# A change to a kernel

A Trainium2 kernel in raw Bass. Each change is traced through the code before it is run; then its result is given, and at the end why.

## The inputs

From the reference program:

~~~python
kernel_name = 'mk_conv_seq_d2_conv_nhwc256_r4_bc0e19'
~~~

The reference program's inputs, by name, type and shape:

~~~text
x: float32 [16, 56, 56, 64]
L0_conv_gamma: float32 [64]
L0_conv_beta: float32 [64]
L1_conv_n1_g: float32 [64]
L1_conv_n1_b: float32 [64]
L1_conv_n2_g: float32 [64]
L1_conv_n2_b: float32 [64]
L1_conv_w1: float32 [2, 8, 8, 8]
L1_conv_b1: float32 [2, 8, 8]
L1_conv_w2: float32 [2, 8, 8, 8]
L1_conv_b2: float32 [2, 8, 8]
L1_conv_mw1: float32 [64, 256]
L1_conv_mb1: float32 [256]
L1_conv_mw2: float32 [256, 64]
L1_conv_mb2: float32 [64]
~~~

## The kernel

This version passes the check below. Parts that the changes do not touch are left out, as marked.

~~~python
from contextlib import ExitStack
import numpy as np
import concourse.bass as bass
from concourse import mybir
F32 = mybir.dt.float32
ALU = mybir.AluOpType
ACT = mybir.ActivationFunctionType
AX_X = mybir.AxisListType.X
B, H, W, C = 16, 56, 56, 64
N_TOK = B * H * W
NB = 8
BS = C // NB
HID = 4 * C
KF = H // 2 + 1
PAIRS = B // 2
ROWS = 2 * H
FREE = W * C
WP = W // 2
CH = C // 2
KR = 2 * KF
KHP = (KF + 1) // 2
SPEC = KF * KF
EPS_COV, EPS_LN, LAM = 1e-3, 1e-5, 0.01
QH = HID // 4
SLICES = 7
SW = W // SLICES
S1, S2, L1, L2, INVW, TR, FIN, B_CHUNKS = 0, 8, 16, 24, 32, 40, 56, 64
A_CHUNKS, C_CHUNKS = 14, 42
RING_A, RING_B, RING_C = 2, 4, 2
B_ACT, B_DVE = 40, 24
C_ACT = 35
def b_reader(k):
    if k < L2:
        return "act", k + 1
    if k < INVW:
        return "dve", k - L2 + 1
    if k < TR:
        return "act", 24 + k - INVW + 1
    if k < FIN:
        j = k - TR
        return ("act", 32 + j // 2 + 1) if j % 2 == 0 else ("dve", 8 + j // 2 + 1)
    return "dve", 16 + k - FIN + 1
def c_reader(k):
    if k == 0:
        return "act", 1
    s, j = (k - 1) // 6, (k - 1) % 6
    if s == SLICES - 1:
        return ("act", 1 + 5 * s + j + 1) if j < 4 else ("dve", SLICES)
    return ("act", 1 + 5 * s + j + 1) if j < 5 else ("dve", s + 1)
CONST_COLS = {"f1": 2 * KR, "f2": 4 * KF, "invw": 2 * 224, "invh": ROWS, "mask1": 128, "mask2": 128,
              "halves": 128, "below": C, "ident": 128, "pilot": 128}
PARAM_COLS = {"w1": 256, "w2": 256, "mw1": 4 * 128, "mw2": 4 * 128, "beta": C, "g1": C, "b1": C, "mb2": C,
              "fb2": 256, "gamma": 1, "g2": 1, "b2": 1, "fb1": 2, "mb1": 4}
def offsets(cols):
    at, out = 0, {}
    for name, n in cols.items():
        out[name] = (at, at + n)
        at += n
    return out, at
def build(nc, x, consts, params, out):
    c_at, c_n = offsets(CONST_COLS)
    p_at, p_n = offsets(PARAM_COLS)
    x_v = x.rearrange("(t b) h w c -> t (b h) (w c)", b=2)
    out_v = out.rearrange("(t b) h w c -> t (b h) (w c)", b=2)
    with ExitStack() as ctx:
        def sb(name, shape):
            return ctx.enter_context(nc.sbuf_tensor(name, shape, F32))
        def sem(name):
            return ctx.enter_context(nc.semaphore(name))
        cst = sb("cst", [128, c_n])
        prm = sb("prm", [128, p_n])
        def cc(name, rows=128):
            return cst[0:rows, c_at[name][0]:c_at[name][1]]
        def pp(name, rows=128):
            return prm[0:rows, p_at[name][0]:p_at[name][1]]
        ident = cc("ident")
        wy = sb("wy", [128, 128])
        w1s = sb("w1s", [128, 256])
        w2s = sb("w2s", [128, 256])
        mw1m = sb("mw1m", [128, 512])
        mw1s = sb("mw1s", [128, 512])
        mw2s = sb("mw2s", [128, 512])
        lo = sb("lo", [128, 256])
        hi = sb("hi", [128, 256])
        hbias = sb("hbias", [128, 4])
        negm = sb("negm", [128, 1])
        nhalf = sb("nhalf", [128, W])
        CW = 130
        xin = sb("xin", [ROWS, FREE])
        ybuf = sb("ybuf", [ROWS, FREE])
        hbuf = sb("hbuf", [ROWS, WP * CW])
        rbuf = sb("rbuf", [ROWS, WP * CW])
        fbuf = sb("fbuf", [ROWS, FREE])
        n2 = sb("n2", [ROWS, FREE])
        xT = sb("xT", [128, WP * ROWS])
        u_r = sb("u_r", [128, CH * 2 * KR])
        p_y = sb("p_y", [128, KHP * 256])
        o_g = sb("o_g", [128, FREE])
        n2T = sb("n2T", [128, 4 * ROWS])
        hid = sb("hid", [128, 4, 4 * ROWS])
        oslice = sb("oslice", [ROWS, 2, SW * C])
        clip = sb("clip", [128, 2, 512])
        stats = sb("stats", [ROWS, W, 6])
        small = sb("small", [ROWS, 8, W])
        psum = ctx.enter_context(nc.psum_tensor("psum", [128, 8, 512], F32))
        s_cst, s_prm, s_x0, s_x1 = sem("s_cst"), sem("s_prm"), sem("s_x0"), sem("s_x1")
        s_ones, s_pilot, s_pilot_sb = sem("s_ones"), sem("s_pilot"), sem("s_pilot_sb")
        s_cent, s_gram = sem("s_cent"), sem("s_gram")
        s_dve, s_pe, s_pool = sem("s_dve"), sem("s_pe"), sem("s_pool")
        gram = psum[:, 0, 0:CW]
        pil = psum[:, 1, 0:C]
        row_ps = psum[0:1, 2, 0:C]
        outer_ps = psum[0:C, 3, 0:C]
        mcol_ps = psum[:, 4, 0:1]
        rowk_ps = [psum[0:C, 5 + j, 0:C + 1] for j in range(2)]
        wt_ps = psum[0:C, 7, 0:C]
        hb_ps = psum[:, 4, 8:12]
        pilot = sb("pilot", [128, C])
        gtmp = sb("gtmp", [C, C + 2])
        elim = sb("elim", [C, 2 * C])
        mult = sb("mult", [C, 4])
        rowd = sb("rowd", [1, 4 * C])
        scol = sb("scol", [C, 4])
        ediag = sb("ediag", [C, C])
        DV_COV = 10
        DV_DIAG = DV_COV + 3 * (C - 1) + 2
        DV_W = DV_DIAG + 2
        with nc.Block() as block:
# ... lines 129 to 131 left out
            @block.sync
            def _(sp):
                sp.dma_start(xin[:], x_v[0]).then_inc(s_x0, 16)
                sp.dma_start(cst[:], consts).then_inc(s_cst, 16)
                sp.dma_start(ybuf[:], x_v[1]).then_inc(s_x1, 16)
                sp.dma_start(prm[:], params).then_inc(s_prm, 16)
                with sp.Fori(1, PAIRS // 2) as i:
                    for j in range(2):
                        sp.wait_ge(s_cent, 2 * i - 1 + j)
                        sp.dma_start(xbuf[j][:], x_v[bass.ds(2 * i + j, 1)].rearrange("o p f -> (o p) f")).then_inc(s_x[j], 16)
            @block.gpsimd
            def _(pool):
                for t in cent:
                    nc.gpsimd.memset(t[:].rearrange("p (w k) -> p w k", k=CW)[:, :, 2 * C:CW], 1.0).then_inc(s_ones, 1)
                nc.gpsimd.memset(nhalf[:], -0.5).then_inc(s_ones, 1)
                nc.gpsimd.memset(wy[:], 0.0).then_inc(s_ones, 1)
                nc.gpsimd.memset(o_g[:], 0.0).then_inc(s_ones, 1)
                nc.gpsimd.memset(u_r[:, KR * W:], 0.0).then_inc(s_ones, 1)
                pool.wait_ge(s_dve, DV_DIAG)
                pool.wait_ge(s_ones, 6)
                nc.gpsimd.tensor_tensor(scol[:, 2:3], scol[:, 1:2], nhalf[0:C, 0:1], ALU.pow).then_inc(s_pool, 1)
            @block.vector
            def _(dve):
                count = [0]
                def link(ins, wait=True):
                    ins.then_inc(s_dve, 1)
                    count[0] += 1
                    if wait:
                        dve.wait_ge(s_dve, count[0])
                dve.wait_ge(s_pilot, 1)
                nc.vector.tensor_copy(pilot[:], pil).then_inc(s_pilot_sb, 1)
                dve.wait_ge(s_pilot_sb, 1)
                dve.wait_ge(s_ones, 2)
                def centre(j, x_count, cent_count):
                    dve.wait_ge(s_x[j], x_count)
                    if cent_count is not None:
                        dve.wait_ge(s_gram, cent_count)
                    nc.vector.tensor_tensor(
                        cent[j][:].rearrange("p (w k) -> p w k", k=CW)[:, :, 0:2 * C].rearrange("p w (t c) -> p w t c", t=2),
                        xbuf[j][:].rearrange("p (w t c) -> p w t c", t=2, c=C),
                        pilot[0:ROWS, :].unsqueeze(1).unsqueeze(1).broadcast_to((ROWS, WP, 2, C)),
                        ALU.subtract).then_inc(s_cent, 1)
                for j in range(2):
                    centre(j, 16, None)
                with dve.Fori(1, PAIRS // 2) as i:
                    for j in range(2):
                        centre(j, 16 * i + 16, 2 * i - 1 + j)
                dve.wait_ge(s_gram, PAIRS)
                link(nc.vector.tensor_copy(gtmp[:], gram[C:2 * C, C:CW]))
                link(nc.vector.tensor_tensor(gtmp[:, 0:C], gram[0:C, 0:C], gtmp[:, 0:C], ALU.add))
# ... lines 182 to 207 left out
                dve.wait_ge(s_pool, 1)
                dve.wait_ge(s_prm, 16)
                link(nc.vector.tensor_tensor(scol[:, 3:4], scol[:, 2:3], pp("gamma", C), ALU.mult))
                link(nc.vector.tensor_scalar(ediag[:], elim[:, C:2 * C], scol[:, 3:4], None, ALU.mult))
                dve.wait_ge(s_pe, 3 + C - 1 + 1)
                link(nc.vector.tensor_copy(wy[0:C, 0:C], wt_ps))
                link(nc.vector.tensor_copy(wy[C:2 * C, C:2 * C], wt_ps))
                link(nc.vector.tensor_copy(negm[:], mcol_ps))
                for t, src, mask in ((w1s, "w1", "mask1"), (w2s, "w2", "mask2")):
                    for h in range(2):
                        link(nc.vector.tensor_tensor(t[:, 128 * h:128 * h + 128],
                                                     pp(src)[:, 128 * h:128 * h + 128], cc(mask), ALU.mult))
                for t, src in ((mw1m, "mw1"), (mw2s, "mw2")):
                    for q in range(4):
                        link(nc.vector.tensor_tensor(t[:, 128 * q:128 * q + 128],
                                                     pp(src)[:, 128 * q:128 * q + 128], cc("halves"), ALU.mult))
                link(nc.vector.tensor_scalar(mw1s[:], mw1m[:], pp("g2"), None, ALU.mult))
                link(nc.vector.tensor_scalar(lo[:], pp("fb2"), -1.0, -LAM, ALU.mult, ALU.add))
                link(nc.vector.tensor_scalar(hi[:], pp("fb2"), -1.0, LAM, ALU.mult, ALU.add))
                dve.wait_ge(s_pe, 3 + C - 1 + 2)
                link(nc.vector.tensor_tensor(hbias[:], hb_ps, pp("mb1"), ALU.add))
            @block.tensor
            def _(pe):
                pe.wait_ge(s_cst, 16)
                pe.wait_ge(s_x0, 16)
                nc.tensor.matmul(pil, cc("pilot", ROWS), xin[:, 0:C], start=True, stop=True).then_inc(s_pilot, 1)
                def gram_tile(j, count, first):
                    pe.wait_ge(s_cent, count)
                    for w in range(WP):
                        last = nc.tensor.matmul(gram, cent[j][:, w * CW:w * CW + 2 * C], cent[j][:, w * CW:w * CW + CW],
                                                start=(first and w == 0), stop=False, skip_group_check=True)
                    last.then_inc(s_gram, 1)
                gram_tile(0, 1, True)
                gram_tile(1, 2, False)
                with pe.Fori(1, PAIRS // 2) as i:
                    for j in range(2):
                        gram_tile(j, 2 * i + 1 + j, False)
                pe.wait_ge(s_dve, 3)
                nc.tensor.matmul(row_ps, gtmp[:, C:C + 1], ident[0:C, 0:C], start=True, stop=True).then_inc(s_pe, 1)
                pe.wait_ge(s_dve, 4)
                nc.tensor.matmul(outer_ps, rowd[:, 0:C], rowd[:, 0:C], start=True, stop=True).then_inc(s_pe, 1)
                pe.wait_ge(s_dve, 6)
                nc.tensor.matmul(mcol_ps, rowd[:, 2 * C:4 * C], ident[0:1, 0:1], start=True, stop=True).then_inc(s_pe, 1)
                for k in range(C - 1):
                    pe.wait_ge(s_dve, DV_COV + 3 * k)
                    nc.tensor.matmul(rowk_ps[k % 2], ident[0:C, k:k + 1].broadcast_to((C, C)), elim[:, k:k + C + 1],
                                     start=True, stop=True).then_inc(s_pe, 1)
                pe.wait_ge(s_dve, DV_W)
                nc.tensor.transpose(wt_ps, ediag[:], ident[0:C, 0:C]).then_inc(s_pe, 1)
                pe.wait_ge(s_dve, DV_W + 3 + 4 + 4)
                for q in range(4):
                    last = nc.tensor.matmul(hb_ps[:, q:q + 1], mw1m[:, 128 * q:128 * q + 128], pp("b2"),
                                            start=True, stop=True)
                last.then_inc(s_pe, 1)
        x_in, pe_a, pe_b, pe_c = sem("x_in"), sem("pe_a"), sem("pe_b"), sem("pe_c")
        a_act, a_dve = sem("a_act"), sem("a_dve")
        b_act, b_dve = sem("b_act"), sem("b_dve")
        c_act, c_dve = sem("c_act"), sem("c_dve")
        var_ready = [sem("var1_ready"), sem("var2_ready")]
        rstd_ready = [sem("rstd1_ready"), sem("rstd2_ready")]
        ln_step = [sem("ln1_step"), sem("ln2_step")]
        norm_step = [sem("norm1_step"), sem("norm2_step")]
        shrink_step = sem("shrink_step")
        n1_ready, h_step, h_ready, r_ready = sem("n1_ready"), sem("h_step"), sem("h_ready"), sem("r_ready")
        n2_ready, f_biased = sem("n2_ready"), sem("f_biased")
        stored = [sem("stored0"), sem("stored1")]
        ring_a = [psum[:, j, :] for j in range(RING_A)]
        ring_b = [psum[:, RING_A + j, :] for j in range(RING_B)]
        ring_c = [psum[:, RING_A + RING_B + j, :] for j in range(RING_C)]
        u_v = u_r[0:ROWS, :].rearrange("p (m j) -> p m j", j=CH)
        r_v = u_r[:, 0:KF * 112]
# ... lines 279 to 284 left out
        def bc(ap2, n):
            return ap2.unsqueeze(2).broadcast_to((ROWS, n, C))
        def row(name, n):
            return pp(name, ROWS).unsqueeze(1).broadcast_to((ROWS, n, C))
        def turn_copy(copy, k):
            w0, n = TURN_W[k]
            t = ring_b[k % RING_B][0:KR, 0:n * 128].rearrange("p (w b c) -> p b w c", b=2, c=C)
            g = o_g[:].rearrange("p (w c) -> p w c", c=C)
            for b in range(2):
                last = copy(g[C * b:C * b + KR, w0:w0 + n, :], t[:, b])
            return last
        with nc.Block() as block:
            @block.sync
            def _(sp):
                def load(p):
                    src = x_v[p] if isinstance(p, int) else x_v[bass.ds(p, 1)].rearrange("o p f -> (o p) f")
                    sp.dma_start(xin[:], src).then_inc(x_in, 16)
                def store(p, s):
                    sp.wait_ge(c_dve, p * SLICES + s + 1)
                    o = out_v[p] if isinstance(p, int) else out_v[bass.ds(p, 1)].rearrange("o p f -> (o p) f")
                    sp.dma_start(o[:, s * SW * C:(s + 1) * SW * C], oslice[:, s % 2, :]).then_inc(stored[s % 2], 16)
                load(0)
                sp.wait_ge(pe_a, 7)
                load(1)
                sp.wait_ge(pe_a, A_CHUNKS + 7)
                load(2)
                with sp.Fori(1, PAIRS - 2) as i:
                    sp.wait_ge(pe_a, (i + 1) * A_CHUNKS + 7)
                    load(i + 2)
                    for s in range(SLICES):
                        store(i - 1, s)
                for p in range(PAIRS - 3, PAIRS):
                    for s in range(SLICES):
                        store(p, s)
                sp.wait_ge(stored[0], 16 * 4 * PAIRS)
                sp.wait_ge(stored[1], 16 * 3 * PAIRS)
            @block.tensor
            def _(pe):
# ... lines 323 to 336 left out
                def free_c(i, k):
                    j = k - RING_C
                    if j < 0:
                        if isinstance(i, int) and i == 0:
                            return ring_c[k % RING_C]
                        who, n = c_reader(j + C_CHUNKS)
                        i = i - 1
                    else:
                        who, n = c_reader(j)
                    if who == "act":
                        pe.wait_ge(c_act, i * C_ACT + n)
                    else:
                        pe.wait_ge(c_dve, i * SLICES + n)
                    return ring_c[k % RING_C]
                def transpose_x(i):
                    pe.wait_ge(x_in, 16 * i + 16)
                    for k in range(7):
                        if k >= RING_A:
                            pe.wait_ge(a_act, i * 7 + k - RING_A + 1)
                        elif not isinstance(i, int) or i > 0:
                            pe.wait_ge(a_dve, i * 7 - RING_A + k + 1)
                        t = ring_a[k % RING_A]
                        for j in range(4):
                            w = 4 * k + j
                            last = nc.tensor.transpose(t[:, j * ROWS:(j + 1) * ROWS], xin[:, w * 128:w * 128 + 128],
                                                       ident[0:ROWS, 0:ROWS])
                        last.then_inc(pe_a, 1)
# ... lines 364 to 374 left out
                def dft_h(i):
                    pe.wait_ge(h_ready, i + 1)
                    for k in range(8):
                        t = free_b(i, S1 + k)
                        for j in range(4):
                            last = nc.tensor.matmul(t[0:ROWS, j * 2 * KR:(j + 1) * 2 * KR], h_w[:, :, 4 * k + j],
                                                    cc("f1", ROWS), start=True, stop=True)
                        last.then_inc(pe_b, 1)
                def dft_w(i):
                    pe.wait_ge(b_act, i * B_ACT + S1 + 8)
                    for k in range(8):
                        t = free_b(i, S2 + k)
                        for j in range(min(4, KF - 4 * k)):
                            last = nc.tensor.matmul(t[:, j * 4 * KF:(j + 1) * 4 * KF], u_r[0:ROWS, (4 * k + j) * 128:(4 * k + j + 1) * 128],
                                                    cc("f2", ROWS), start=True, stop=True)
                        last.then_inc(pe_b, 1)
                def layer_1(i):
                    pe.wait_ge(b_act, i * B_ACT + S2 + 8)
                    for k in range(8):
                        half, b, part = k // 4, k // 2 % 2, k % 2
                        t = free_b(i, L1 + k)
                        a, z = L1_PARTS[part]
                        nc.tensor.matmul(t[:, 0:(z - a) * KF], w1s[:, 128 * half:128 * half + 128],
                                         p_v[:, b, half, a:z, :].rearrange("p k w -> p (k w)"),
                                         start=True, stop=True).then_inc(pe_b, 1)
                def layer_2(i, half):
                    pe.wait_ge(b_act, i * B_ACT + L1 + 4 * half + 4)
# ... lines 402 to 423 left out
                def turn(i, ks):
                    pe.wait_ge(b_act, i * B_ACT + 32)
                    for k in ks:
                        t = free_b(i, TR + k)
                        w0, n = TURN_W[k]
                        for j in range(n):
                            w = w0 + j
                            last = nc.tensor.transpose(t[0:TURN_M, j * 128:j * 128 + 128],
                                                       u_r[:, w:w + W * (TURN_M - 1) + 1:W], ident)
                        last.then_inc(pe_b, 1)
                def inv_h(i):
                    for k in range(8):
                        pe.wait_ge(b_act, i * B_ACT + 32 + k + 1)
                        pe.wait_ge(b_dve, i * B_DVE + 8 + k + 1)
                        t = free_b(i, FIN + k)
                        nc.tensor.matmul(t[0:ROWS, 0:7 * C], cc("invh", GR), o_g[0:GR, k * 7 * C:(k + 1) * 7 * C],
                                         start=True, stop=True).then_inc(pe_b, 1)
                def transpose_n(i, s):
                    k = 0 if s == 0 else 5 + 6 * (s - 1)
                    if s == 0:
                        pe.wait_ge(n2_ready, 2 * i + 1)
                    if s == 3:
                        pe.wait_ge(n2_ready, 2 * i + 2)
                    t = free_c(i, k)
                    for j in range(4):
                        w = 4 * s + j
                        last = nc.tensor.transpose(t[:, j * ROWS:(j + 1) * ROWS], n2[:, w * 128:w * 128 + 128],
                                                   ident[0:ROWS, 0:ROWS])
                    last.then_inc(pe_c, 1)
                def mlp(i, s):
                    pe.wait_ge(c_act, i * C_ACT + (1 if s == 0 else 5 * s + 1))
                    for q in range(4):
                        t = free_c(i, 1 + 6 * s + q)
                        nc.tensor.matmul(t[:, 0:4 * ROWS], mw1s[:, 128 * q:128 * q + 128], n2T[:],
                                         start=True, stop=True).then_inc(pe_c, 1)
                    if s < SLICES - 1:
                        transpose_n(i, s + 1)
                    k = 6 + 6 * s if s < SLICES - 1 else C_CHUNKS - 1
                    t = free_c(i, k)
                    pe.wait_ge(c_act, i * C_ACT + 1 + 5 * s + 4)
                    for j in range(4):
                        for q in range(4):
                            last = nc.tensor.matmul(t[0:ROWS, j * 128:j * 128 + 128], hid[:, q, j * ROWS:(j + 1) * ROWS],
                                                    mw2s[:, 128 * q:128 * q + 128], start=(q == 0), stop=(q == 3))
                    last.then_inc(pe_c, 1)
                def step(i, ahead, behind):
                    dft_h(i)
                    if ahead:
                        transpose_x(i + 1)
                    dft_w(i)
                    layer_1(i)
                    if ahead:
                        whiten(i + 1)
                    if behind:
                        transpose_n(i - 1, 0)
                        mlp(i - 1, 0)
                    layer_2(i, 0)
                    if behind:
                        mlp(i - 1, 1)
                    layer_2(i, 1)
                    if behind:
                        mlp(i - 1, 2)
                    inv_w(i, range(0, 4))
                    if behind:
                        mlp(i - 1, 3)
                    inv_w(i, range(4, 8))
                    if behind:
                        mlp(i - 1, 4)
                    turn(i, range(0, 8))
                    if behind:
                        mlp(i - 1, 5)
                    turn(i, range(8, 16))
                    if behind:
                        mlp(i - 1, 6)
                    inv_h(i)
# ... lines 499 to 508 left out
            def _(act):
                def ev_x(i):
                    for k in range(7):
                        act.wait_ge(pe_a, i * A_CHUNKS + k + 1)
                        nc.scalar.activation(xT[:, k * 4 * ROWS:(k + 1) * 4 * ROWS], ring_a[k % RING_A][:, 0:4 * ROWS],
                                             ACT.Identity, bias=negm[:]).then_inc(a_act, 1)
                def ev_dft_h(i):
                    for k in range(8):
                        act.wait_ge(pe_b, i * B_CHUNKS + S1 + k + 1)
                        nc.scalar.copy(u_v[:, :, 4 * k:4 * k + 4],
                                       ring_b[k % RING_B][0:ROWS, 0:8 * KR].rearrange("p (j m) -> p m j", j=4)
                                       ).then_inc(b_act, 1)
                def ev_dft_w(i):
                    for k in range(8):
                        act.wait_ge(pe_b, i * B_CHUNKS + S2 + k + 1)
                        n = min(4, KF - 4 * k)
                        t = ring_b[k % RING_B][:, 0:n * 4 * KF].rearrange("p (k s h w) -> p s h k w", s=2, h=2, w=KF)
# ... lines 526 to 530 left out
                def ev_layer_1(i):
                    for k in range(8):
                        half, b, part = k // 4, k // 2 % 2, k % 2
                        act.wait_ge(pe_b, i * B_CHUNKS + L1 + k + 1)
                        a, z = L1_PARTS[part]
                        t = ring_b[k % RING_B][:, 0:(z - a) * KF]
# ... lines 537 to 542 left out
                def ev_inv_w(i, ks):
                    for k in ks:
                        act.wait_ge(pe_b, i * B_CHUNKS + INVW + k + 1)
                        n = min(4, KF - 4 * k) * 112
                        nc.scalar.copy(r_v[:, k * 448:k * 448 + n], ring_b[k % RING_B][:, 0:n]).then_inc(b_act, 1)
                def ev_turn(i, ks):
                    for k in ks:
                        act.wait_ge(pe_b, i * B_CHUNKS + TR + k + 1)
                        turn_copy(nc.scalar.copy, k).then_inc(b_act, 1)
                def ev_n2(i, s):
                    k = 0 if s == 0 else 5 + 6 * (s - 1)
                    act.wait_ge(pe_c, i * C_CHUNKS + k + 1)
                    nc.scalar.copy(n2T[:], ring_c[k % RING_C][:, 0:4 * ROWS]).then_inc(c_act, 1)
                def gelu(i, s):
                    for q in range(4):
                        k = 1 + 6 * s + q
                        act.wait_ge(pe_c, i * C_CHUNKS + k + 1)
                        nc.scalar.activation(hid[:, q, :], ring_c[k % RING_C][:, 0:4 * ROWS], ACT.Gelu,
                                             bias=hbias[:, q:q + 1]).then_inc(c_act, 1)
                    if s < SLICES - 1:
                        ev_n2(i, s + 1)
                def step(i, ahead, behind):
                    ev_dft_h(i)
                    if ahead:
                        ev_x(i + 1)
                    ev_dft_w(i)
                    ev_layer_1(i)
                    if behind:
                        ev_n2(i - 1, 0)
                        gelu(i - 1, 0)
                        gelu(i - 1, 1)
                        gelu(i - 1, 2)
                    ev_inv_w(i, range(0, 4))
                    if behind:
                        gelu(i - 1, 3)
                    ev_inv_w(i, range(4, 8))
                    if behind:
                        gelu(i - 1, 4)
                    ev_turn(i, range(0, 8, 2))
                    if behind:
                        gelu(i - 1, 5)
                    ev_turn(i, range(8, 16, 2))
                    if behind:
                        gelu(i - 1, 6)
# ... lines 587 to 595 left out
            def _(dve):
                def moments(src, i, ln):
                    at, count = 4 * ln, [0]
                    def link(ins):
                        ins.then_inc(ln_step[ln], 1)
                        count[0] += 1
                        dve.wait_ge(ln_step[ln], i * 7 + count[0])
# ... lines 603 to 610 left out
                    link(nc.vector.scalar_tensor_tensor(var, var, 1.0 / C, dev, ALU.mult, ALU.add))
                    nc.vector.tensor_scalar(var, var, EPS_LN, None, ALU.add).then_inc(var_ready[ln], 1)
                    link(nc.vector.tensor_tensor(mean, me, mo, ALU.add))
                    link(nc.vector.tensor_scalar(mean, mean, 0.5, None, ALU.mult))
                def normalise(src, dst, i, ln, k):
                    w0, n = k * WP, WP
                    mean, rstd = small[:, 4 * ln, w0:w0 + n], small[:, 4 * ln + 3, w0:w0 + n]
                    s = src[:, w0 * C:(w0 + n) * C].rearrange("p (w c) -> p w c", c=C)
                    d = dst[:, w0 * C:(w0 + n) * C].rearrange("p (w c) -> p w c", c=C)
                    nc.vector.tensor_tensor(d, s, bc(mean, n), ALU.subtract).then_inc(norm_step[ln], 1)
                    dve.wait_ge(norm_step[ln], i * 2 + k + 1)
                    return nc.vector.tensor_tensor(d, d, bc(rstd, n), ALU.mult)
                def ln1_norm(i):
                    dve.wait_ge(rstd_ready[0], i + 1)
                    normalise(ybuf, h_nat, i, 0, 0)
                    normalise(ybuf, h_nat, i, 0, 1).then_inc(n1_ready, 1)
                def ln2(i):
                    moments(fbuf, i, 1)
                    dve.wait_ge(rstd_ready[1], i + 1)
                    for k in range(2):
                        normalise(fbuf, n2, i, 1, k).then_inc(n2_ready, 1)
                def ev_whiten(i):
                    if not isinstance(i, int) or i > 0:
                        dve.wait_ge(r_ready, i)
                    for k in range(7):
                        dve.wait_ge(pe_a, i * A_CHUNKS + 7 + k + 1)
                        nc.vector.tensor_tensor(
                            ybuf[:, k * 512:(k + 1) * 512].rearrange("p (w c) -> p w c", c=C),
                            ring_a[(k + 7) % RING_A][0:ROWS, :].rearrange("p (w c) -> p w c", c=C),
                            row("beta", 8), ALU.add).then_inc(a_dve, 1)
                def shrink(i, half):
                    for k in range(4):
                        c = 4 * half + k
                        dve.wait_ge(pe_b, i * B_CHUNKS + L2 + c + 1)
                        if c >= 2:
                            dve.wait_ge(b_dve, i * B_DVE + c - 1)
                        t = ring_b[c % RING_B]
                        parts = [(2 * KR, 0, 4)] if k < 3 else [(2 * KR, 0, 2), (KR, 2, 3)]
                        for p, (rows, a, z) in enumerate(parts):
                            n = z - a
                            v = t[0:rows, a * 128:z * 128]
                            q = clip[0:rows, k % 2, a * 128:z * 128]
                            lohi = [m[0:rows, 128 * half:128 * half + 128].unsqueeze(1).broadcast_to((rows, n, 128))
                                    for m in (lo, hi)]
                            v3, q3 = (m.rearrange("p (k m) -> p k m", m=128) for m in (v, q))
                            at = 2 * (c + (1 if half == 1 else 0) + p)
                            nc.vector.tensor_tensor(q3, v3, lohi[0], ALU.max).then_inc(shrink_step, 1)
                            dve.wait_ge(shrink_step, i * 20 + at + 1)
                            nc.vector.tensor_tensor(q3, q3, lohi[1], ALU.min).then_inc(shrink_step, 1)
                            dve.wait_ge(shrink_step, i * 20 + at + 2)
                            for r in range(2):
                                yk = y_v[0:rows, 4 * k + a:4 * k + z, 128 * r:128 * r + 128].rearrange(
                                    "p k (b h j) -> p h k b j", b=2, h=2)[:, half]
                                last = nc.vector.tensor_tensor(
                                    yk, v3.rearrange("p k (r b j) -> p r k b j", r=2, b=2)[:, r],
                                    q3.rearrange("p k (r b j) -> p r k b j", r=2, b=2)[:, r], ALU.subtract)
                        last.then_inc(b_dve, 1)
                def ev_mlp(i, s):
                    k = 6 + 6 * s if s < SLICES - 1 else C_CHUNKS - 1
                    dve.wait_ge(pe_c, i * C_CHUNKS + k + 1)
                    if s == 0:
                        dve.wait_ge(f_biased, i + 1)
                    uses = 4 if s % 2 == 0 else 3
                    if s >= 2 or not isinstance(i, int) or i > 0:
                        dve.wait_ge(stored[s % 2], 16 * (i * uses + s // 2))
                    nc.vector.tensor_tensor(oslice[:, s % 2, :], ring_c[k % RING_C][0:ROWS, :],
                                            fbuf[:, s * SW * C:(s + 1) * SW * C], ALU.add).then_inc(c_dve, 1)
                def ev_turn(i, ks):
                    for k in ks:
                        dve.wait_ge(pe_b, i * B_CHUNKS + TR + k + 1)
                        turn_copy(nc.vector.tensor_copy, k).then_inc(b_dve, 1)
                def ev_inv_h(i):
                    dve.wait_ge(r_ready, i + 1)
                    if not isinstance(i, int) or i > 0:
                        dve.wait_ge(c_dve, i * SLICES)
                    for k in range(8):
                        dve.wait_ge(pe_b, i * B_CHUNKS + FIN + k + 1)
                        nc.vector.tensor_tensor(fbuf[:, k * 7 * C:(k + 1) * 7 * C], ring_b[k % RING_B][0:ROWS, 0:7 * C],
                                                r_nat[:, k * 7 * C:(k + 1) * 7 * C], ALU.add).then_inc(b_dve, 1)
                def step(i, ahead, behind):
                    if behind:
                        dve.wait_ge(b_dve, i * B_DVE)
                        ln2(i - 1)
                    if ahead:
                        ev_whiten(i + 1)
                    if behind:
                        ev_mlp(i - 1, 0)
                    shrink(i, 0)
                    if behind:
                        ev_mlp(i - 1, 1)
                    shrink(i, 1)
                    if behind:
                        ev_mlp(i - 1, 2)
                    if ahead:
                        dve.wait_ge(a_dve, (i + 2) * 7)
                        moments(ybuf, i + 1, 0)
                    if behind:
                        ev_mlp(i - 1, 3)
                    if ahead:
                        ln1_norm(i + 1)
                    if behind:
                        ev_mlp(i - 1, 4)
                    ev_turn(i, range(1, 8, 2))
                    if behind:
                        ev_mlp(i - 1, 5)
                    ev_turn(i, range(9, 16, 2))
                    if behind:
                        ev_mlp(i - 1, 6)
                    ev_inv_h(i)
# ... lines 720 to 723 left out
                step(0, True, False)
                with dve.Fori(1, PAIRS - 1) as i:
                    step(i, True, True)
                step(PAIRS - 1, False, True)
                dve.wait_ge(b_dve, PAIRS * B_DVE)
                ln2(PAIRS - 1)
                for s in range(SLICES):
                    ev_mlp(PAIRS - 1, s)
            @block.gpsimd
            def _(pool):
                def rstd(i, ln):
                    pool.wait_ge(var_ready[ln], i + 1)
                    nc.gpsimd.tensor_tensor(small[:, 4 * ln + 3, :], small[:, 4 * ln + 2, :], nhalf[0:ROWS, :],
                                            ALU.pow).then_inc(rstd_ready[ln], 1)
                h3, y3, r3, f3 = (t.rearrange("p (w c) -> p w c", c=C) for t in (h_nat, ybuf[:], r_nat, fbuf[:]))
                def scale_h(i):
                    pool.wait_ge(n1_ready, i + 1)
                    nc.gpsimd.tensor_tensor(h3, h3, row("g1", W), ALU.mult).then_inc(h_step, 1)
                    pool.wait_ge(h_step, i + 1)
                    nc.gpsimd.tensor_tensor(h3, h3, row("b1", W), ALU.add).then_inc(h_ready, 1)
                def residual(i):
                    if not isinstance(i, int) or i > 0:
                        pool.wait_ge(b_dve, i * B_DVE)
                    pool.wait_ge(h_ready, i + 1)
                    nc.gpsimd.tensor_tensor(r3, h3, y3, ALU.add).then_inc(r_ready, 1)
                def bias_f(i):
                    pool.wait_ge(n2_ready, 2 * i + 2)
                    nc.gpsimd.tensor_tensor(f3, f3, row("mb2", W), ALU.add).then_inc(f_biased, 1)
                rstd(0, 0)
                scale_h(0)
# ... lines 754 to 767 left out
GR = C + KR
TURN_M = 65
L1_PARTS = [(0, 15), (15, KF)]
TURN_W = [(7 * (k // 2) + (0 if k % 2 == 0 else 4), 4 if k % 2 == 0 else 3) for k in range(16)]
def constants():
    at, n = offsets(CONST_COLS)
    c = np.zeros((128, n), np.float32)
    def put(name, m):
        c[:m.shape[0], at[name][0]:at[name][1]] = m.reshape(m.shape[0], -1)
    pos, k = np.arange(H), np.arange(KF)
# ... lines 778 to 812 left out
    m2 = np.zeros((2, 2, CH, 2, 2, CH))
    for b in range(2):
        for r in range(2):
            m2[b, r, :, 0, b] = same * (1.0 if r == 0 else -1.0)
            m2[b, r, :, 1, b] = same
    put("mask2", m2.reshape(128, -1))
    put("halves", np.kron(np.eye(2), np.ones((64, 64))))
    put("below", -np.tril(np.ones((C, C)), -1))
    put("ident", np.eye(128))
    put("pilot", np.full((ROWS, 128), 1.0 / ROWS))
    return c
def layout(i):
    at, n = offsets(PARAM_COLS)
    p = np.zeros((128, n), np.float32)
    def put(name, m):
        p[:m.shape[0], at[name][0]:at[name][1]] = m.reshape(m.shape[0], -1)
    def rows(v):
        return np.broadcast_to(v.reshape(1, -1), (128, v.size))
    G = CH // BS
    w1 = i["L1_conv_w1"].reshape(2, 2, G, BS, BS)
    w2 = i["L1_conv_w2"].reshape(2, 2, G, BS, BS)
# ... lines 834 to 840 left out
    a = np.zeros((2, 2, G, BS, 2, 2, 2, G, BS), np.float32)
    for r in range(2):
        for ro in range(2):
            part = ro if r == 0 else 1 - ro
            a[:, r, :, :, :, ro] = w2[part].transpose(1, 2, 0, 3)[None, :, :, :, None, None, :]
    put("w2", a.reshape(128, -1))
    m = i["L1_conv_mw1"].reshape(1, C, 4, 1, QH)
    put("mw1", np.broadcast_to(m, (2, C, 4, 2, QH)).reshape(128, -1))
    m = i["L1_conv_mw2"].reshape(4, QH, C).transpose(1, 0, 2)[None, :, :, None, :]
    put("mw2", np.broadcast_to(m, (2, QH, 4, 2, C)).reshape(128, -1))
    put("beta", rows(i["L0_conv_beta"]))
    put("g1", rows(i["L1_conv_n1_g"]))
    put("b1", rows(i["L1_conv_n1_b"]))
    put("mb2", rows(i["L1_conv_mb2"]))
    fb2 = i["L1_conv_b2"].reshape(2, 2, CH).transpose(1, 0, 2)
    put("fb2", rows(np.broadcast_to(fb2[:, :, None, :], (2, 2, 2, CH))))
    put("gamma", i["L0_conv_gamma"].reshape(C, 1))
    put("g2", np.tile(i["L1_conv_n2_g"], 2).reshape(128, 1))
    put("b2", np.tile(i["L1_conv_n2_b"], 2).reshape(128, 1))
    fb1 = i["L1_conv_b1"].reshape(2, 2, CH).transpose(0, 2, 1)
    put("fb1", np.broadcast_to(fb1[None], (2, 2, CH, 2)).reshape(128, 2))
    mb1 = i["L1_conv_mb1"].reshape(4, QH).T
    put("mb1", np.broadcast_to(mb1[None], (2, QH, 4)).reshape(128, 4))
    return p
def kernel(**inputs):
    import numpy as _np
    import concourse.bacc as _bacc
    from concourse.bass_utils import run_bass_kernel_spmd as _run
    i = {k: _np.asarray(v) for k, v in inputs.items()}
    arrays = {"x_dram": _np.ascontiguousarray(i["x"]), "consts_dram": constants(), "params_dram": layout(i)}
    nc = _bacc.Bacc("TRN2", target_bir_lowering=False, num_devices=1)
    aps = {k: nc.dram_tensor(k, v.shape, F32, kind="ExternalInput").ap() for k, v in arrays.items()}
    out = nc.dram_tensor("out_dram", (B, H, W, C), F32, kind="ExternalOutput").ap()
    build(nc, aps["x_dram"], aps["consts_dram"], aps["params_dram"], out)
    r = _run(nc, [arrays], core_ids=[0])
    return r.results[0]["out_dram"]
~~~

## The check

Each version is built for the chip and then run in the instruction-level simulator with its race detector on. The run must end, and the outputs must be finite and agree with the reference within bounds. A version can fail by a data race, a semaphore race, a deadlock, NaN or inf, wrong values, a read of memory that it has not written, or a refusal by the build. The simulator fills memory that was never written with NaN and refuses most reads of bytes that still belong to an earlier tile. The race detector takes semaphore waits and drains, with what follows from them, as order. Queue order serves between TensorE's matmuls and transposes, except in the row-tile case below; on another engine it does not order a compute instruction's write after an earlier compute instruction's read, whatever the distance. It also counts as data races, when nothing orders them, two engines on one PSUM bank and 32-partition quadrant, reads included; two matmuls from different row tiles of one tiling mode into one bank and quadrant; and two Pool instructions in which different Q7 cores both read or both write the same 16 partitions, the cores being counted from each operand's start partition. A wait on an engine's compute instruction covers its earlier compute instructions. Most reads of SBUF or PSUM bytes last written under another tensor's name are refused, padding included.

## Change 1, to the kernel above

~~~diff
--- before.py
+++ after.py
@@ -3,6 +3,7 @@
 import concourse.bass as bass
 from concourse import mybir
 F32 = mybir.dt.float32
+F32R = mybir.dt.float32r
 ALU = mybir.AluOpType
 ACT = mybir.ActivationFunctionType
 AX_X = mybir.AxisListType.X
@@ -21,14 +22,14 @@
 KHP = (KF + 1) // 2
 SPEC = KF * KF
 EPS_COV, EPS_LN, LAM = 1e-3, 1e-5, 0.01
-QH = HID // 4
+HH = HID // 2
 SLICES = 7
 SW = W // SLICES
 S1, S2, L1, L2, INVW, TR, FIN, B_CHUNKS = 0, 8, 16, 24, 32, 40, 56, 64
 A_CHUNKS, C_CHUNKS = 14, 42
 RING_A, RING_B, RING_C = 2, 4, 2
 B_ACT, B_DVE = 40, 24
-C_ACT = 35
+C_ACT, C_DVE = 28, 14
 def b_reader(k):
     if k < L2:
         return "act", k + 1
@@ -40,17 +41,23 @@
         j = k - TR
         return ("act", 32 + j // 2 + 1) if j % 2 == 0 else ("dve", 8 + j // 2 + 1)
     return "dve", 16 + k - FIN + 1
+def lo_done(s):
+    return 1 if s == 0 else 2 * s
+def out_done(s):
+    return C_DVE if s == SLICES - 1 else 2 * s + 3
 def c_reader(k):
     if k == 0:
-        return "act", 1
+        return "dve", lo_done(0)
     s, j = (k - 1) // 6, (k - 1) % 6
-    if s == SLICES - 1:
-        return ("act", 1 + 5 * s + j + 1) if j < 4 else ("dve", SLICES)
-    return ("act", 1 + 5 * s + j + 1) if j < 5 else ("dve", s + 1)
+    if j < 4:
+        return "act", 4 * s + j + 1
+    if j == 4 and s < SLICES - 1:
+        return "dve", lo_done(s + 1)
+    return "dve", out_done(s)
 CONST_COLS = {"f1": 2 * KR, "f2": 4 * KF, "invw": 2 * 224, "invh": ROWS, "mask1": 128, "mask2": 128,
-              "halves": 128, "below": C, "ident": 128, "pilot": 128}
-PARAM_COLS = {"w1": 256, "w2": 256, "mw1": 4 * 128, "mw2": 4 * 128, "beta": C, "g1": C, "b1": C, "mb2": C,
-              "fb2": 256, "gamma": 1, "g2": 1, "b2": 1, "fb1": 2, "mb1": 4}
+              "below": C, "ident": 128, "pilot": 128}
+PARAM_COLS = {"w1": 256, "w2": 256, "mw1": HID, "mw2": 2 * 128, "beta": C, "g1": C, "b1": C, "mb2": C,
+              "fb2": 256, "gamma": 1, "g2": 1, "b2": 1, "fb1": 2, "mb1": 2}
 def offsets(cols):
     at, out = 0, {}
     for name, n in cols.items():
@@ -63,8 +70,8 @@
     x_v = x.rearrange("(t b) h w c -> t (b h) (w c)", b=2)
     out_v = out.rearrange("(t b) h w c -> t (b h) (w c)", b=2)
     with ExitStack() as ctx:
-        def sb(name, shape):
-            return ctx.enter_context(nc.sbuf_tensor(name, shape, F32))
+        def sb(name, shape, dtype=F32):
+            return ctx.enter_context(nc.sbuf_tensor(name, shape, dtype))
         def sem(name):
             return ctx.enter_context(nc.semaphore(name))
         cst = sb("cst", [128, c_n])
@@ -77,12 +84,12 @@
         wy = sb("wy", [128, 128])
         w1s = sb("w1s", [128, 256])
         w2s = sb("w2s", [128, 256])
-        mw1m = sb("mw1m", [128, 512])
-        mw1s = sb("mw1s", [128, 512])
-        mw2s = sb("mw2s", [128, 512])
+        mw1s = sb("mw1s", [128, HID])
+        mw1h = sb("mw1h", [128, HID], F32R)
+        mw1l = sb("mw1l", [128, HID], F32R)
         lo = sb("lo", [128, 256])
         hi = sb("hi", [128, 256])
-        hbias = sb("hbias", [128, 4])
+        hbias = sb("hbias", [128, 2])
         negm = sb("negm", [128, 1])
         nhalf = sb("nhalf", [128, W])
         CW = 130
@@ -96,8 +103,8 @@
         u_r = sb("u_r", [128, CH * 2 * KR])
         p_y = sb("p_y", [128, KHP * 256])
         o_g = sb("o_g", [128, FREE])
-        n2T = sb("n2T", [128, 4 * ROWS])
-        hid = sb("hid", [128, 4, 4 * ROWS])
+        n2T = sb("n2T", [128, 2, 4 * ROWS], F32R)
+        hid = sb("hid", [HH, 2, 2, 4 * ROWS])
         oslice = sb("oslice", [ROWS, 2, SW * C])
         clip = sb("clip", [128, 2, 512])
         stats = sb("stats", [ROWS, W, 6])
@@ -114,7 +121,7 @@
         mcol_ps = psum[:, 4, 0:1]
         rowk_ps = [psum[0:C, 5 + j, 0:C + 1] for j in range(2)]
         wt_ps = psum[0:C, 7, 0:C]
-        hb_ps = psum[:, 4, 8:12]
+        hb_ps = psum[:, 4, 8:10]
         pilot = sb("pilot", [128, C])
         gtmp = sb("gtmp", [C, C + 2])
         elim = sb("elim", [C, 2 * C])
@@ -217,11 +224,9 @@
                     for h in range(2):
                         link(nc.vector.tensor_tensor(t[:, 128 * h:128 * h + 128],
                                                      pp(src)[:, 128 * h:128 * h + 128], cc(mask), ALU.mult))
-                for t, src in ((mw1m, "mw1"), (mw2s, "mw2")):
-                    for q in range(4):
-                        link(nc.vector.tensor_tensor(t[:, 128 * q:128 * q + 128],
-                                                     pp(src)[:, 128 * q:128 * q + 128], cc("halves"), ALU.mult))
-                link(nc.vector.tensor_scalar(mw1s[:], mw1m[:], pp("g2"), None, ALU.mult))
+                link(nc.vector.tensor_scalar(mw1s[:], pp("mw1"), pp("g2"), None, ALU.mult))
+                link(nc.vector.tensor_copy(mw1h[:], mw1s[:]))
+                link(nc.vector.tensor_tensor(mw1l[:], mw1s[:], mw1h[:].bitcast(F32), ALU.subtract))
                 link(nc.vector.tensor_scalar(lo[:], pp("fb2"), -1.0, -LAM, ALU.mult, ALU.add))
                 link(nc.vector.tensor_scalar(hi[:], pp("fb2"), -1.0, LAM, ALU.mult, ALU.add))
                 dve.wait_ge(s_pe, 3 + C - 1 + 2)
@@ -254,9 +259,10 @@
                                      start=True, stop=True).then_inc(s_pe, 1)
                 pe.wait_ge(s_dve, DV_W)
                 nc.tensor.transpose(wt_ps, ediag[:], ident[0:C, 0:C]).then_inc(s_pe, 1)
-                pe.wait_ge(s_dve, DV_W + 3 + 4 + 4)
-                for q in range(4):
-                    last = nc.tensor.matmul(hb_ps[:, q:q + 1], mw1m[:, 128 * q:128 * q + 128], pp("b2"),
+                pe.wait_ge(s_prm, 16)
+                pe.wait_ge(s_dve, DV_W + 3)
+                for m in range(2):
+                    last = nc.tensor.matmul(hb_ps[:, m:m + 1], pp("mw1", C)[:, HH * m:HH * m + HH], pp("b2", C),
                                             start=True, stop=True)
                 last.then_inc(s_pe, 1)
         x_in, pe_a, pe_b, pe_c = sem("x_in"), sem("pe_a"), sem("pe_b"), sem("pe_c")
@@ -269,7 +275,7 @@
         norm_step = [sem("norm1_step"), sem("norm2_step")]
         shrink_step = sem("shrink_step")
         n1_ready, h_step, h_ready, r_ready = sem("n1_ready"), sem("h_step"), sem("h_ready"), sem("r_ready")
-        n2_ready, f_biased = sem("n2_ready"), sem("f_biased")
+        n2_ready, f_biased, hi_ready = sem("n2_ready"), sem("f_biased"), sem("hi_ready")
         stored = [sem("stored0"), sem("stored1")]
         ring_a = [psum[:, j, :] for j in range(RING_A)]
         ring_b = [psum[:, RING_A + j, :] for j in range(RING_B)]
@@ -300,7 +306,7 @@
                     src = x_v[p] if isinstance(p, int) else x_v[bass.ds(p, 1)].rearrange("o p f -> (o p) f")
                     sp.dma_start(xin[:], src).then_inc(x_in, 16)
                 def store(p, s):
-                    sp.wait_ge(c_dve, p * SLICES + s + 1)
+                    sp.wait_ge(c_dve, p * C_DVE + out_done(s))
                     o = out_v[p] if isinstance(p, int) else out_v[bass.ds(p, 1)].rearrange("o p f -> (o p) f")
                     sp.dma_start(o[:, s * SW * C:(s + 1) * SW * C], oslice[:, s % 2, :]).then_inc(stored[s % 2], 16)
                 load(0)
@@ -346,7 +352,7 @@
                     if who == "act":
                         pe.wait_ge(c_act, i * C_ACT + n)
                     else:
-                        pe.wait_ge(c_dve, i * SLICES + n)
+                        pe.wait_ge(c_dve, i * C_DVE + n)
                     return ring_c[k % RING_C]
                 def transpose_x(i):
                     pe.wait_ge(x_in, 16 * i + 16)
@@ -451,20 +457,27 @@
                                                    ident[0:ROWS, 0:ROWS])
                     last.then_inc(pe_c, 1)
                 def mlp(i, s):
-                    pe.wait_ge(c_act, i * C_ACT + (1 if s == 0 else 5 * s + 1))
+                    pe.wait_ge(c_dve, i * C_DVE + lo_done(s))
                     for q in range(4):
+                        v, m = q // 2, q % 2
                         t = free_c(i, 1 + 6 * s + q)
-                        nc.tensor.matmul(t[:, 0:4 * ROWS], mw1s[:, 128 * q:128 * q + 128], n2T[:],
-                                         start=True, stop=True).then_inc(pe_c, 1)
+                        for wt, p in ((mw1h, 0), (mw1l, 1)):
+                            last = nc.tensor.matmul(t[:, 0:4 * ROWS], wt[:, HH * m:HH * m + HH], n2T[:, v, :],
+                                                    start=(p == 0), stop=(p == 1))
+                        last.then_inc(pe_c, 1)
                     if s < SLICES - 1:
                         transpose_n(i, s + 1)
                     k = 6 + 6 * s if s < SLICES - 1 else C_CHUNKS - 1
                     t = free_c(i, k)
-                    pe.wait_ge(c_act, i * C_ACT + 1 + 5 * s + 4)
-                    for j in range(4):
-                        for q in range(4):
-                            last = nc.tensor.matmul(t[0:ROWS, j * 128:j * 128 + 128], hid[:, q, j * ROWS:(j + 1) * ROWS],
-                                                    mw2s[:, 128 * q:128 * q + 128], start=(q == 0), stop=(q == 3))
+                    pe.wait_ge(c_act, i * C_ACT + 4 * s + 4)
+                    for w in range(SW):
+                        at, zeros = (w * C, 32) if w < SW - 1 else (w * C - 32, 0)
+                        for m in range(2):
+                            last = nc.tensor.matmul(t[0:ROWS, at:at + 96],
+                                                    hid[:, m, w % 2, (w // 2) * ROWS:(w // 2 + 1) * ROWS],
+                                                    pp("mw2")[:, 128 * m + zeros:128 * m + zeros + 96],
+                                                    start=(w == 0 and m == 0), stop=(w == SW - 1 and m == 1),
+                                                    skip_group_check=True)
                     last.then_inc(pe_c, 1)
                 def step(i, ahead, behind):
                     dft_h(i)
@@ -552,13 +565,15 @@
                 def ev_n2(i, s):
                     k = 0 if s == 0 else 5 + 6 * (s - 1)
                     act.wait_ge(pe_c, i * C_CHUNKS + k + 1)
-                    nc.scalar.copy(n2T[:], ring_c[k % RING_C][:, 0:4 * ROWS]).then_inc(c_act, 1)
+                    for v in range(2):
+                        nc.scalar.copy(n2T[C * v:C * v + C, v, :],
+                                       ring_c[k % RING_C][C * v:C * v + C, 0:4 * ROWS]).then_inc(hi_ready, 1)
                 def gelu(i, s):
                     for q in range(4):
                         k = 1 + 6 * s + q
                         act.wait_ge(pe_c, i * C_CHUNKS + k + 1)
-                        nc.scalar.activation(hid[:, q, :], ring_c[k % RING_C][:, 0:4 * ROWS], ACT.Gelu,
-                                             bias=hbias[:, q:q + 1]).then_inc(c_act, 1)
+                        nc.scalar.activation(hid[:, q % 2, q // 2, :], ring_c[k % RING_C][:, 0:4 * ROWS], ACT.Gelu,
+                                             bias=hbias[:, q % 2:q % 2 + 1]).then_inc(c_act, 1)
                     if s < SLICES - 1:
                         ev_n2(i, s + 1)
                 def step(i, ahead, behind):
@@ -665,7 +680,18 @@
                                     yk, v3.rearrange("p k (r b j) -> p r k b j", r=2, b=2)[:, r],
                                     q3.rearrange("p k (r b j) -> p r k b j", r=2, b=2)[:, r], ALU.subtract)
                         last.then_inc(b_dve, 1)
+                def ev_rest(i, s):
+                    k = 0 if s == 0 else 5 + 6 * (s - 1)
+                    dve.wait_ge(pe_c, i * C_CHUNKS + k + 1)
+                    for v in range(2):
+                        dve.wait_ge(hi_ready, i * 2 * SLICES + 2 * s + v + 1)
+                        last = nc.vector.tensor_tensor(n2T[C * (1 - v):C * (1 - v) + C, v, :],
+                                                       ring_c[k % RING_C][C * v:C * v + C, 0:4 * ROWS],
+                                                       n2T[C * v:C * v + C, v, :].bitcast(F32), ALU.subtract)
+                    last.then_inc(c_dve, 1)
                 def ev_mlp(i, s):
+                    if s < SLICES - 1:
+                        ev_rest(i, s + 1)
                     k = 6 + 6 * s if s < SLICES - 1 else C_CHUNKS - 1
                     dve.wait_ge(pe_c, i * C_CHUNKS + k + 1)
                     if s == 0:
@@ -682,7 +708,7 @@
                 def ev_inv_h(i):
                     dve.wait_ge(r_ready, i + 1)
                     if not isinstance(i, int) or i > 0:
-                        dve.wait_ge(c_dve, i * SLICES)
+                        dve.wait_ge(c_dve, i * C_DVE)
                     for k in range(8):
                         dve.wait_ge(pe_b, i * B_CHUNKS + FIN + k + 1)
                         nc.vector.tensor_tensor(fbuf[:, k * 7 * C:(k + 1) * 7 * C], ring_b[k % RING_B][0:ROWS, 0:7 * C],
@@ -694,6 +720,7 @@
                     if ahead:
                         ev_whiten(i + 1)
                     if behind:
+                        ev_rest(i - 1, 0)
                         ev_mlp(i - 1, 0)
                     shrink(i, 0)
                     if behind:
@@ -727,6 +754,7 @@
                 step(PAIRS - 1, False, True)
                 dve.wait_ge(b_dve, PAIRS * B_DVE)
                 ln2(PAIRS - 1)
+                ev_rest(PAIRS - 1, 0)
                 for s in range(SLICES):
                     ev_mlp(PAIRS - 1, s)
             @block.gpsimd
@@ -816,7 +844,6 @@
             m2[b, r, :, 0, b] = same * (1.0 if r == 0 else -1.0)
             m2[b, r, :, 1, b] = same
     put("mask2", m2.reshape(128, -1))
-    put("halves", np.kron(np.eye(2), np.ones((64, 64))))
     put("below", -np.tril(np.ones((C, C)), -1))
     put("ident", np.eye(128))
     put("pilot", np.full((ROWS, 128), 1.0 / ROWS))
@@ -844,10 +871,10 @@
             part = ro if r == 0 else 1 - ro
             a[:, r, :, :, :, ro] = w2[part].transpose(1, 2, 0, 3)[None, :, :, :, None, None, :]
     put("w2", a.reshape(128, -1))
-    m = i["L1_conv_mw1"].reshape(1, C, 4, 1, QH)
-    put("mw1", np.broadcast_to(m, (2, C, 4, 2, QH)).reshape(128, -1))
-    m = i["L1_conv_mw2"].reshape(4, QH, C).transpose(1, 0, 2)[None, :, :, None, :]
-    put("mw2", np.broadcast_to(m, (2, QH, 4, 2, C)).reshape(128, -1))
+    put("mw1", np.tile(i["L1_conv_mw1"], (2, 1)))
+    m = np.zeros((HH, 2, 128), np.float32)
+    m[:, :, 32:32 + C] = i["L1_conv_mw2"].reshape(2, HH, C).transpose(1, 0, 2)
+    put("mw2", m)
     put("beta", rows(i["L0_conv_beta"]))
     put("g1", rows(i["L1_conv_n1_g"]))
     put("b1", rows(i["L1_conv_n1_b"]))
@@ -859,8 +886,7 @@
     put("b2", np.tile(i["L1_conv_n2_b"], 2).reshape(128, 1))
     fb1 = i["L1_conv_b1"].reshape(2, 2, CH).transpose(0, 2, 1)
     put("fb1", np.broadcast_to(fb1[None], (2, 2, CH, 2)).reshape(128, 2))
-    mb1 = i["L1_conv_mb1"].reshape(4, QH).T
-    put("mb1", np.broadcast_to(mb1[None], (2, QH, 4)).reshape(128, 4))
+    put("mb1", i["L1_conv_mb1"].reshape(2, HH).T)
     return p
 def kernel(**inputs):
     import numpy as _np
~~~

### Trace

1. Hunks in order.
- `F32R` added; `HH = 128`; `C_ACT, C_DVE = 28, 14`; `lo_done`, `out_done`, `c_reader` recount `c_act`/`c_dve`.
- "halves" dropped; `mw1` 256 columns, `mw2` 256, `mb1` 2.
- `sb` takes a dtype; `mw1h`, `mw1l`, `n2T` [128,2,448] are F32R; `hid` [128,2,2,448]; `hbias` and `hb_ps` (bank 4) two columns.
- Setup DVE: scale, copy to `mw1h`, remainder to `mw1l`. Setup PE: waits `s_prm` 16, `s_dve` `DV_W + 3`; two bias matmuls.
- `hi_ready` added; `store`, `free_c`, `ev_inv_h` use `C_DVE`.
- `mlp`: two-matmul groups in banks 6/7; second layer in 96-column windows.
- `ev_n2` writes the high halves and increments `hi_ready`; `gelu` reindexed; `ev_rest` added on DVE, incrementing `c_dve`.
- `layout`: `mw1` tiled, `mw2` zero-padded, `mb1` reshaped.

2. Counts. DVE order per pair: `ev_rest(0)`=1; `ev_mlp(0)`: rest(1)=2, out(0)=3; `ev_mlp(1)`: rest(2)=4, out(1)=5; `ev_mlp(5)`: rest(6)=12, out(5)=13; out(6)=14. `lo_done` gives 1, 2, 4, 12 and `out_done` gives 3, 5, 13, 14: they match. `c_act` is 4 per `gelu`, 28 per pair. `hi_ready` is 2 per slice, 14 per pair, and the wait is `i * 2 * SLICES + 2 * s + v + 1`. The ACT epilogue lies in lines 587 to 595, left out; it calls the same helpers at most.

3. Ring C. s=0: chunks 1 to 4 (banks 7,6,7,6), transpose 5 (bank 7), output 6 (bank 6). `free_c(i,2)` needs chunk 0: `c_dve` 1. Chunk 7 needs chunk 5: j=4, `lo_done(1)`=2. Chunk 8 needs chunk 6: `out_done(0)`=3. Chunk 41 needs 39: s=6, j=2, act 27. Next pair: chunk 0 needs 40 (act 28), chunk 1 needs 41 (s=6, j=4, falls to `out_done(6)`=14). A DVE release also covers the ACT read of the transposed chunk, since `ev_rest` waited for both `hi_ready` counts. Every bank is released by its last reader.

4. Do ACT and DVE collide on one bank in `ev_n2`/`ev_rest`? DVE v=0 reads partitions 0:64 after `hi_ready` +1, while ACT may read 64:128 of the same bank. The Trainium skill, "PSUM — Partial Sum Buffer", states that different quadrants of one bank may be accessed together. DVE v=1 waits +2. After the `c_dve` increment PE may refill. The next ACT read of that bank follows `pe_c`. No overlap by quadrant.

5. `n2T` writers and readers. ACT writes [0:64,0] and [64:128,1]; DVE writes [64:128,0] and [0:64,1]: all four blocks, disjoint, under the name `n2T`. PE reads after `c_dve >= lo_done(s)`. The increment sits on the last DVE instruction and covers v=0. Overwrite for s+1: ACT waits `pe_c` for the transpose chunk 5+6s, issued after the four first-layer groups, whose increments precede it on PE; DVE waits the same count. The DVE read of the high block for slice s precedes `c_dve`, hence mlp(s), hence the transpose, hence the next ACT write. Closed by `pe.wait_ge(c_dve, i * C_DVE + lo_done(s))`.

6. Operands of `ev_rest`. One input PSUM, one SBUF, both starting at partition C*v; output on the other half. Only one SBUF input, so the two-quadrant hang rule does not apply. The passing code has half-shifted writes with a PSUM input (`wy[C:2 * C, C:2 * C]` from `wt_ps`), which supports but does not prove legality for `tensor_tensor`; `gtmp` lines show only the unshifted form. On engine writes of float32r, and on a `bitcast(F32)` read of them, the Trainium skill does not say. Both matmul operands are F32R, K=128, M=128, N=448 ≤ 512.

7. Deadlock? PE: `transpose_n(0)` needs `n2_ready` from `ln2`, which DVE runs first. DVE `ev_whiten(i+1)` needs `whiten`, issued on PE before `transpose_n`. `ev_rest(0)` needs ACT `ev_n2`, after `ev_layer_1`, whose PE work is earlier. mlp(0): groups, gelu, transpose 5, ACT `ev_n2(1)`, DVE rest(1), output 6, out(0). DVE then `shrink(i,0)` needs `layer_2(i,0)`, issued before mlp(1). mlp(1) needs `c_dve` 2 and 3, both before `shrink`. mlp(2) needs 4 and 5 from `ev_mlp(1)`, which follows `shrink(0)` and needs only mlp(1). `layer_2(i,1)` needs `shrink(0)` releases, already passed. For s=3, rest(4) follows `moments`; s=4 follows `ln1_norm`; mlp(4) needs 8 and 9, neither behind `turn`. mlp(5) needs 10, 11 from `ev_mlp(4)`, before DVE `ev_turn(1..7)`. ACT `gelu(3)` precedes `ev_inv_w(4..8)` as PE orders them. No cycle.

8. Setup. After `DV_W` the links are two `wy` copies and `negm` = `DV_W + 3`, so the read of `mcol_ps` in bank 4 ends before `hb_ps` is written. `hbias` waits for `s_pe`. The removed wait `DV_W + 11` guarded `mw1m`, now replaced by `prm` with `s_prm`. Bias: `mw1[0:64, m-half]^T · b2[0:64]`, K=64, row tile 0 for both; column 8 keeps its data when the second start clears bits. `mb1.reshape(2,HH).T` matches. Each setup DVE step after `DV_W` is linked by a wait.

9. First-layer values. Transpose j gives partitions (pixel v, channel). `n2T[:,0]` = [hi; lo], `n2T[:,1]` = [lo; hi]. `mw1` is tiled over both halves, `g2` too. Sum: Wh·(hi+lo) + Wl·(hi+lo) = W·x. Chunk q: v=q//2, m=q%2; gelu writes `hid[:, q % 2, q // 2]` with bias q%2; indices agree. Pixel w = 2j+v reads `hid[:, m, w % 2, (w // 2)*112...]`.

10. Second layer. `mw2` per half: 32 zeros, 64 data, 32 zeros. w=0: `zeros`=32, columns 32:128, window 0:96: data 0:64, zeros 64:96. w=1: window 64:160. w=6: 384:480. w=7: `at`=416, `zeros`=0, columns 0:96: zeros at 416:448, data at 448:512. Only the first matmul starts. The PSUM page of the Trainium skill states that a start clears the bits of the whole bank on the written quadrants (112 partitions: all four), and that later matmuls overwrite where clear and add where set. w=1, m=0: 64:96 adds onto zeros, 96:160 overwrites. w=7: 416:480 adds, 480:512 overwrites. Zeros times finite `hid` add nothing. All 512 columns are written. Operands fp32, K=128.

11. `hid` reuse. PE reads after `c_act >= 4s+4`. Next gelu writes wait on `pe_c` chunks issued after the output chunk. `store` waits `out_done(s)`; the `stored` counts are untouched; `ev_inv_h` waits 14 per pair, the last `fbuf` read.

12. Space. Removed 3×2 KiB; added 3×1 KiB; `n2T` +1792 B; `hid` equal; `cst` −512 B, `prm` about −2 KiB. Net smaller.

13. Weighing. No ordering, count or value fault follows from the printed lines. The riskiest new access is the ACT/DVE split read of the transposed bank, closed by `dve.wait_ge(hi_ready, ...)` and the quadrant split. The open risk is a build refusal of the float32r forms or the mixed windows, on which nothing printed decides. The version should pass.

Verdict before the run: it passes the check (chance of passing: 66 in 100).

### Result

The version passed the check.

## Why change 1 passed

A near version failed with a data race:

~~~text
PsumBankConflict: PSUM bank conflict (core 0): DVE READ(psum) and the earlier PE WRITE(psum) both use PSUM bank 4, partitions 0-31, and nothing orders them: the earlier instruction is PE instruction #294 and engine DVE is only synchronized with PE instructions through #292.
Prior Instruction I-895 :  PE Matmult out=[dt.float32@psum_set+2057:[[4096, 128], [1, 1]]] in=[dt.float32@prm_set+1538:[[1543, 64], [1, 1]], dt.float32@prm_set+640:[[1543, 64], [1, 128]]] start_tensor_calc=True stop_tensor_calc=True tile_size=(64, 128) tile_position=(0, 0)  update:S[s_pe]++1
[cut]
~~~

From that version to this one:

~~~diff
--- before.py
+++ after.py
@@ -261,4 +261,5 @@
                 nc.tensor.transpose(wt_ps, ediag[:], ident[0:C, 0:C]).then_inc(s_pe, 1)
                 pe.wait_ge(s_prm, 16)
+                pe.wait_ge(s_dve, DV_W + 3)
                 for m in range(2):
                     last = nc.tensor.matmul(hb_ps[:, m:m + 1], pp("mw1", C)[:, HH * m:HH * m + HH], pp("b2", C),
~~~

The weakest place was PSUM bank 4 in the setup block, shared by `mcol_ps = psum[:, 4, 0:1]` and `hb_ps = psum[:, 4, 8:10]`. The change removed `mw1m`, so the old wait `DV_W + 3 + 4 + 4` looked spent, yet it also held the bias matmuls behind `link(nc.vector.tensor_copy(negm[:], mcol_ps))`. That copy is the third link after `DV_W`, following the two `wy` copies, so `pe.wait_ge(s_dve, DV_W + 3)` is the smallest count that covers it.

The near version lacks that line. Its message names the PE matmul I-895, output offset 2057 = 4·512 + 9, which is `hb_ps[:, 1:2]`, against a DVE read of bank 4 synchronized only through PE instruction #292. That read is the `negm` copy: earlier DVE reads lie before `DV_W`, which PE waits for, the `wy` copies read bank 7, and the `hbias` read waits for `+ 2`, while the `negm` copy follows only `dve.wait_ge(s_pe, 3 + C - 1 + 1)`, the transpose.

The deciding rule comes from the Trainium skill, "PSUM — Partial Sum Buffer", and the message agrees: two engines on one bank and quadrant collide even at different columns, here 0 and 9. Behaviour on a chip, float32r precision included: not run.

The trace in hindsight. Step 8 decided it: `DV_W + 3` ends the `mcol_ps` read before `hb_ps` is written. Step 12 holds: `mw1s` counts among the three removed at 2 KiB and among the three added at 1 KiB, and the net is smaller. Two clauses are too wide. Step 6 says that the `gtmp` lines show only the unshifted form, which holds for the `tensor_tensor` alone, since `tensor_copy(gtmp[:], gram[C:2 * C, C:CW])` moves partitions 64:128 to 0:64. Step 7 says that `ev_mlp(1)` needs only mlp(1), but after the first pair it also waits on `stored[1]`. Step 7 took the waits of `whiten`, `layer_2` and `free_b` from left-out lines, step 2 the ACT epilogue, and step 9 assumed high plus remainder restores the value. The run settles the doubts of steps 6 and 13 for build and simulator: float32r writes, the `bitcast(F32)` reads, the half-shifted `tensor_tensor` output and the overlapping 96-column windows were accepted.

To carry over. When a change removes the buffer that a semaphore wait seemed to guard, list everything else that count covered, in particular an earlier read by another engine of the PSUM bank and quadrant that the next matmul writes, even at other columns.
